# Bounding the number of indirect stores in flight on the GpSimd queue: row scatters and result stores

A Trainium2 kernel in raw Bass, reviewed for correctness before it was run.

## The reference

~~~python
import numpy as np
import jax
import jax.numpy as jnp
def _softmax(x, axis=-1):
    return jax.nn.softmax(x, axis=axis)
def _gelu(x):
    return jax.nn.gelu(x, approximate=True)
def _silu(x):
    return jax.nn.silu(x)
def _sigmoid(x):
    return jax.nn.sigmoid(x)
def _layernorm(x, axis=-1, eps=1e-05):
    m = jnp.mean(x, axis=axis, keepdims=True)
    v = jnp.var(x, axis=axis, keepdims=True)
    return (x - m) / jnp.sqrt(v + eps)
def _scatter_add(tgt, idx, src, axis=0):
    return tgt.at[idx].add(src)
def _segment_sum(src, seg, n):
    return jax.ops.segment_sum(src, seg, n)
kernel_name = 'mk_flamingo_gated_d1_seqx_r8_4a3878'
def setup_inputs(seed: int=0):
    np.random.seed(seed)
    _w = jnp.asarray
    def _rec_inputs():
        import jax
        import jax.numpy as jnp
        _rk = jax.random.key(seed)
        x = -0.0002928 + 1 * jax.random.normal(jax.random.fold_in(_rk, 1), (16, 128, 128), jnp.float32)
        _lenS = 128 - jax.random.randint(jax.random.fold_in(_rk, 7), (16,), 0, max(1, 128 // 4) + 1, jnp.int32)
        _lenS2 = 128 - jax.random.randint(jax.random.fold_in(_rk, 8), (16,), 0, max(1, 128 // 4) + 1, jnp.int32)
        _ctx_1024P = jax.random.normal(jax.random.fold_in(_rk, 11), (16, 16, 128), jnp.float32)
        _ctx_1024c = jax.random.dirichlet(jax.random.fold_in(_rk, 511), 0.3 * jnp.ones((16,), jnp.float32), (16, 128))
        _ctx_1024t = jnp.einsum('bsk,bkd->bsd', _ctx_1024c, _ctx_1024P)
        _ctx_1024t = _ctx_1024t * jax.lax.rsqrt(jnp.mean(jnp.square(_ctx_1024t)) + 1e-12) * 0.953939
        ctx_1024 = -1.39393e-06 + 0.999914 * (_ctx_1024t + 0.3 * jax.random.normal(jax.random.fold_in(_rk, 611), (16, 128, 128), jnp.float32))
        _g = jax.random.normal(jax.random.fold_in(_rk, 9001), (2, 1), jnp.float32)
        _g = jnp.sign(_g) * jnp.maximum(jnp.abs(_g), 1.0) + (_g == 0) * 1.0
        g_xattn = _g[0]
        g_ffn = _g[1]
        return (x, ctx_1024, g_xattn, g_ffn)
    x, ctx_1024, g_xattn, g_ffn = _rec_inputs()
    def _L0_xattn_setup():
        import jax, jax.numpy as jnp
        import numpy as np
        D = 128
        H = 16
        HD = D // H
        SCALE = float(np.sqrt(HD))
        key = jax.random.key(seed)
        ks = jax.random.split(key, 12)
        B, T = (2, 256)
        std = 1.0 / np.sqrt(D)
        return {'query': jax.random.normal(ks[0], (B, T, D), jnp.float32), 'key_': jax.random.normal(ks[1], (B, T, D), jnp.float32), 'value': jax.random.normal(ks[2], (B, T, D), jnp.float32), 'Wq': jax.random.normal(ks[3], (D, D), jnp.float32) * std, 'bq': jax.random.normal(ks[4], (D,), jnp.float32) * std, 'Wk': jax.random.normal(ks[5], (D, D), jnp.float32) * std, 'bk': jax.random.normal(ks[6], (D,), jnp.float32) * std, 'Wv': jax.random.normal(ks[7], (D, D), jnp.float32) * std, 'bv': jax.random.normal(ks[8], (D,), jnp.float32) * std, 'Wo': jax.random.normal(ks[9], (D, D), jnp.float32) * std, 'bo': jax.random.normal(ks[10], (D,), jnp.float32) * std}
    _L0_xattn_all = _L0_xattn_setup()
    _L0_xattn_in = {k: v for k, v in _L0_xattn_all.items() if k in ('Wq', 'bq', 'Wk', 'bk', 'Wv', 'bv', 'Wo', 'bo')}
    del _L0_xattn_all
    def _L0_ffn_setup():
        import jax, jax.numpy as jnp
        import numpy as np
        B, S, D, E, K = (4, 256, 128, 8, 2)
        H = 4 * D
        key = jax.random.key(seed)
        ks = jax.random.split(key, 4)
        sc = lambda n: 1.0 / np.sqrt(n)
        return {'x': jax.random.normal(ks[0], (B, S, D), jnp.float32), 'gate_w': jax.random.normal(ks[1], (D, E), jnp.float32) * sc(D), 'gate_b': jnp.zeros((E,), jnp.float32), 'w1': jax.random.normal(ks[2], (E, D, H), jnp.float32) * sc(D), 'b1': jnp.zeros((E, H), jnp.float32), 'w2': jax.random.normal(ks[3], (E, H, D), jnp.float32) * sc(H), 'b2': jnp.zeros((E, D), jnp.float32)}
    _L0_ffn_all = _L0_ffn_setup()
    _L0_ffn_in = {k: v for k, v in _L0_ffn_all.items() if k in ('gate_w', 'gate_b', 'w1', 'b1', 'w2', 'b2')}
    del _L0_ffn_all
    return {'x': x, 'ctx_1024': ctx_1024, 'g_xattn': g_xattn, 'g_ffn': g_ffn, 'L0_xattn_Wq': _L0_xattn_in['Wq'], 'L0_xattn_bq': _L0_xattn_in['bq'], 'L0_xattn_Wk': _L0_xattn_in['Wk'], 'L0_xattn_bk': _L0_xattn_in['bk'], 'L0_xattn_Wv': _L0_xattn_in['Wv'], 'L0_xattn_bv': _L0_xattn_in['bv'], 'L0_xattn_Wo': _L0_xattn_in['Wo'], 'L0_xattn_bo': _L0_xattn_in['bo'], 'L0_ffn_gate_w': _L0_ffn_in['gate_w'], 'L0_ffn_gate_b': _L0_ffn_in['gate_b'], 'L0_ffn_w1': _L0_ffn_in['w1'], 'L0_ffn_b1': _L0_ffn_in['b1'], 'L0_ffn_w2': _L0_ffn_in['w2'], 'L0_ffn_b2': _L0_ffn_in['b2']}
def reference(x, ctx_1024, g_xattn, g_ffn, L0_xattn_Wq, L0_xattn_bq, L0_xattn_Wk, L0_xattn_bk, L0_xattn_Wv, L0_xattn_bv, L0_xattn_Wo, L0_xattn_bo, L0_ffn_gate_w, L0_ffn_gate_b, L0_ffn_w1, L0_ffn_b1, L0_ffn_w2, L0_ffn_b2):
    import jax
    import jax.numpy as jnp
    def _L0_xattn_ref(query, key_, value, Wq, bq, Wk, bk, Wv, bv, Wo, bo):
        import jax, jax.numpy as jnp
        import numpy as np
        D = 128
        H = 16
        HD = D // H
        SCALE = float(np.sqrt(HD))
        B, Tq, _ = query.shape
        Q = (query @ Wq.T + bq).reshape(B, Tq, H, HD).transpose(0, 2, 1, 3)
        K = (key_ @ Wk.T + bk).reshape(B, -1, H, HD).transpose(0, 2, 1, 3)
        V = (value @ Wv.T + bv).reshape(B, -1, H, HD).transpose(0, 2, 1, 3)
        scores = jnp.einsum('bhqd,bhkd->bhqk', Q, K) / SCALE
        attn = jax.nn.softmax(scores, axis=-1)
        ctx = jnp.einsum('bhqk,bhkd->bhqd', attn, V)
        ctx = ctx.transpose(0, 2, 1, 3).reshape(B, Tq, D)
        return ctx @ Wo.T + bo
    def _L0_ffn_ref(x, gate_w, gate_b, w1, b1, w2, b2):
        import jax, jax.numpy as jnp
        import numpy as np
        B, S, D, E, K = (4, 256, 128, 8, 2)
        H = 4 * D
        Bx, Sx, Dx = x.shape
        n_exp = w1.shape[0]
        logits = jnp.einsum('bsd,de->bse', x, gate_w) + gate_b
        scores = jax.nn.softmax(logits, axis=-1)
        topk_s, topk_i = jax.lax.top_k(scores, K)
        onehot = jax.nn.one_hot(topk_i, n_exp, dtype=scores.dtype)
        dispatch = jnp.einsum('bske,bsk->bse', onehot, topk_s)
        xf = x.reshape(-1, Dx)
        wf = dispatch.reshape(-1, n_exp)
        out = jnp.zeros_like(xf)
        for i in range(n_exp):
            wi = wf[:, i:i + 1]
            h = jax.nn.relu(xf * wi @ w1[i] + b1[i])
            y = h @ w2[i] + b2[i]
            out = jnp.where(wi > 0, y, out)
        return out.reshape(Bx, Sx, Dx)
    x = x + jnp.tanh(g_xattn[0]) * _L0_xattn_ref(_layernorm(x, axis=-1), ctx_1024, ctx_1024, L0_xattn_Wq, L0_xattn_bq, L0_xattn_Wk, L0_xattn_bk, L0_xattn_Wv, L0_xattn_bv, L0_xattn_Wo, L0_xattn_bo)
    x = x + jnp.tanh(g_ffn[0]) * _L0_ffn_ref(_layernorm(x, axis=-1), L0_ffn_gate_w, L0_ffn_gate_b, L0_ffn_w1, L0_ffn_b1, L0_ffn_w2, L0_ffn_b2)
    return x
_drawn_inputs = setup_inputs
def setup_inputs(seed=0):
    import zlib
    import numpy as np
    out = dict(_drawn_inputs(seed))
    spreads = {'L0_ffn_gate_b': (0.0, 0.1), 'L0_ffn_b1': (0.0, 0.1), 'L0_ffn_b2': (0.0, 0.1)}
    factors = {}
    for name, (base, spread) in spreads.items():
        noise = np.random.default_rng([zlib.crc32(name.encode()), seed]).standard_normal(out[name].shape)
        drawn = base * np.exp(spread * noise) if base else spread * noise
        out[name] = jnp.asarray(drawn.astype(out[name].dtype))
    for name, factor in factors.items():
        out[name] = (out[name] * factor).astype(out[name].dtype)
    return out
~~~

## The kernel before

This version passed the check below.

Parts that the change does not touch are left out, as marked.

~~~python
import numpy as np
import concourse.bass as bass
from concourse import mybir
from contextlib import ExitStack
SEQS, QLEN, D = 16, 128, 128
HEADS, HD = 16, 8
EXPERTS, HID = 8, 512
TOKENS = SEQS * QLEN
P = 128
CHUNK = 4
CT = CHUNK * QLEN
CHUNKS = SEQS // CHUNK
PAIRS = HEADS // 2
TERMS = 6
SLOTS = 8
HALVES = 2
ROWS = 64
RING = 2
NPART = 3
VW = HD + 1
VZ = 2 * VW
HC = HID // P
CAP = TOKENS + P
TILES = TOKENS // P + EXPERTS - 1
XW = D + EXPERTS
RW = 144
SCALE_AT, SHIFT_AT, TOKEN_AT = XW, XW + 1, XW + 2
WROW = HID + HC * D + HC
WARM = 10
EPS = 1e-5
EXP_LEAST = -87.33654475
GROUP = CHUNK
GROUPS = SEQS // GROUP
EARLY = -(-((SEQS - GROUP) * QLEN - EXPERTS * (P - 1)) // P)
LATE = TILES - EARLY
FIRST_PACK = (("wk", D), ("bk", 1), ("wq", D), ("bq", 1), ("ident", P), ("bv", 1))
VALUE_PACK = (("wv", D),)
LATE_PACK = (("wo", D), ("wog", EXPERTS), ("gate_w", EXPERTS), ("centre", P), ("wo_rows", D), ("bo_col", 1),
             ("expert_no", EXPERTS), ("region", EXPERTS), ("upto", EXPERTS * EXPERTS), ("tiles_no", TILES),
             ("token_no", SEQS), ("row_no", 1), ("spare", RW))
HALF_PACK = (("identb", P), ("before", P))
ROW_PACK = (("bo", D), ("bog", EXPERTS), ("gate_b", EXPERTS), ("gates", 2))
TERM_PARTS = {"q": (0, 1, 2, 0, 1, 0), "k": (0, 0, 0, 1, 1, 2)}
def build(nc, io):
    fp32, bf16 = mybir.dt.float32, mybir.dt.bfloat16
    i32, u32 = mybir.dt.int32, mybir.dt.uint32
    ALU, ACT, AX = mybir.AluOpType, mybir.ActivationFunctionType, mybir.AxisListType
    ds = bass.ds
    rows_dram = nc.dram_tensor("rows_dram", [EXPERTS * CAP + P, RW], fp32, kind="Internal").ap()
    with ExitStack() as ctx:
        def sb(name, shape, dt=fp32):
            return ctx.enter_context(nc.sbuf_tensor(name, shape, dt))
        def sem(name):
            return ctx.enter_context(nc.semaphore(name))
        packs = {n: sb(f"{n}_pack", [P, sum(w for _, w in fields)], dt)
                 for n, fields, dt in (("first", FIRST_PACK, fp32), ("value", VALUE_PACK, fp32), ("late", LATE_PACK, fp32),
                                       ("half", HALF_PACK, bf16), ("row", ROW_PACK, fp32))}
        def field(pack, fields, name, width=None):
            at = 0
            for n, w in fields:
                if n == name:
                    return packs[pack][:, at:at + (width or w)]
                at += w
        wk, bk, wq, bq, ident, bv = (field("first", FIRST_PACK, n) for n, _ in FIRST_PACK)
        wv = field("value", VALUE_PACK, "wv")
        wox = field("late", LATE_PACK, "wo", XW)
        (_, wog, gate_w, centre, wo_rows, bo_col, expert_no, region, upto, tiles_no, token_no, row_no, spare) = (
            field("late", LATE_PACK, n) for n, _ in LATE_PACK)
        upto = upto.rearrange("p (e f) -> p e f", e=EXPERTS)
        identb, before = (field("half", HALF_PACK, n) for n, _ in HALF_PACK)
        box = field("row", ROW_PACK, "bo", XW)
        _, bog, gate_b, gate_in = (field("row", ROW_PACK, n) for n, _ in ROW_PACK)
        gates = sb("gates", [P, 2])
        junk = sb("junk", [P, 1])
        onesb = sb("onesb", [P, P], bf16)
        gwc = sb("gwc", [P, EXPERTS])
        b2g = sb("b2g", [P, EXPERTS, D])
        x = sb("x", [P, SEQS, XW])
        routed = sb("routed", [P, SEQS, RW])
        ctxT = sb("ctxT", [P, TOKENS])
        stats = sb("stats", [P, SEQS, 6])
        mv = sb("mv", [P, SEQS, 2])
        veps, shift, rstd, power, std = (sb(n, [P, SEQS]) for n in ("veps", "shift", "rstd", "power", "std"))
        stats2 = sb("stats2", [P, SEQS, 6])
        mv2 = sb("mv2", [P, SEQS, 2])
        veps2, rstd2 = sb("veps2", [P, SEQS]), sb("rstd2", [P, SEQS])
        xn = [sb(f"xn{u}", [P, CHUNK, D]) for u in range(RING)]
        xnT = [sb(f"xnT{u}", [P, CT]) for u in range(RING)]
        rest = {n: [sb(f"{n}_rest{u}", [P, CT]) for u in range(RING)] for n in "kq"}
        part = {n: [sb(f"{n}_part{u}", [P, NPART, CT], bf16) for u in range(RING)] for n in "kq"}
        stack = {n: sb(f"{n}_stack", [P, CHUNKS, PAIRS, CT], bf16) for n in "qk"}
        qst, kst = stack["q"], stack["k"]
        vall = sb("vall", [P, SEQS, PAIRS, 2 * VZ])
        smax = [sb(f"smax{u}", [P, 2, PAIRS]) for u in range(2)]
        nmax = [sb(f"nmax{u}", [P, 2, 2, PAIRS], bf16) for u in range(2)]
        nmaxT = [sb(f"nmaxT{u}", [4 * PAIRS, P], bf16) for u in range(2)]
        probs = [sb(f"probs{u}", [P, HALVES, 2, CHUNK, P]) for u in range(2)]
        oT = [sb(f"oT{u}", [P, HALVES, P]) for u in range(2)]
        rsum = [sb(f"rsum{u}", [P, PAIRS, 2]) for u in range(2)]
        heads_out = [sb(f"heads_out{u}", [P, PAIRS, 2, HD]) for u in range(2)]
        headsT = sb("headsT", [P, P])
        E3 = [P, SEQS, EXPERTS]
        logit, top, shifted, escore, hit = (sb(n, E3) for n in ("logit", "top", "shifted", "escore", "hit"))
        found = sb("found", E3, u32)
        best2 = sb("best2", [P, SEQS, 2])
        chosenb = [sb(f"chosenb{g}", [P, GROUP + 1, EXPERTS], bf16) for g in range(GROUPS)]
        apart, lead, pickno, esum, erec, w_a, w_b, weight, place = (
            sb(n, [P, SEQS]) for n in ("apart", "lead", "pickno", "esum", "erec", "w_a", "w_b", "weight", "place"))
        rowpos = sb("rowpos", [P, SEQS], u32)
        count_i = sb("count_i", [P, EXPERTS], i32)
        full, ends, adjust, left, behind = (sb(n, [P, EXPERTS]) for n in ("full", "ends", "adjust", "left", "behind"))
        done = sb("done", [P, EXPERTS + 1])
        tab8 = sb("tab8", [P, EXPERTS, EXPERTS])
        past = sb("past", [P, LATE, EXPERTS])
        tile_e, tile_r, tile_at, tile_end = (sb(n, [P, LATE]) for n in ("tile_e", "tile_r", "tile_at", "tile_end"))
        bases, limit, limit_step = sb("bases", [P, GROUPS, EXPERTS]), sb("limit", [P, EXPERTS + 1]), sb("limit_step", [P, EXPERTS])
        again, token = (sb(n, [P, TILES], i32) for n in ("again", "token"))
        past_limit = sb("past_limit", [P, LATE, EXPERTS])
        first_at = sb("first_at", [P, 1])
        tab = sb("tab", [1, 2 * TILES], i32)
        R, LOADS, FETCH = 6, 12, 4
        assert EARLY < R
        spaces = {n: stack[n][:, :, :, :].rearrange("p c g t -> p (c g t)").bitcast(fp32) for n in "qk"}
        used = {"q": 0, "k": 0}
        def take(n, place_):
            used[place_] += n
            assert used[place_] <= spaces[place_].shape[-1]
            return spaces[place_][:, used[place_] - n:used[place_]]
        wexp = sb("wexp", [P, EXPERTS, WROW])
        w1cur = [take(HID + HC, "q") for u in range(R)]
        rows = [take(RW, "q") for t in range(TILES)]
        scaled = [take(D, "q") for u in range(R)]
        rowsT = [take(P, "q") for u in range(R)]
        hidT = [take(HC * P, "k").rearrange("p (c t) -> p c t", c=HC) for u in range(R)]
        result = [take(D, "k") for t in range(TILES)]
        pairs = [ctx.enter_context(nc.psum_tensor(f"pair{i}", [P, 2 * CT], fp32)) for i in range(3)]
        act_bank, dve_bank = (ctx.enter_context(nc.psum_tensor(f"bank{i}", [P, CT], fp32)) for i in (6, 7))
        bank = [pair[:, k * CT:(k + 1) * CT] for pair in pairs for k in range(2)]
        bank += [act_bank[:, :], dve_bank[:, :]]
        pv_out = act_bank[:, 0:HALVES * P].rearrange("p (t q) -> p t q", t=HALVES)
        heads_turned = act_bank[:, 256:384]
        max_turned = act_bank[0:4 * PAIRS, 384:384 + P // 2].bitcast(bf16)
        pv_turned = dve_bank[:, 0:HALVES * P]
        projected = dve_bank[:, 256:256 + XW]
        gate_x = dve_bank[:, 392:392 + CHUNK * EXPERTS]
        ranks = dve_bank[:, 424:424 + (GROUP + 1) * EXPERTS].rearrange("p (t e) -> p t e", e=EXPERTS)
        s_first, s_wv, s_row, s_half, s_late, s_b2 = (
            sem(f"{n}_loaded") for n in ("first_pack", "value_pack", "row_pack", "half_pack", "late_pack", "b2_rows"))
        s_xin = [sem(f"x_{c}_loaded") for c in range(CHUNKS)]
        s_cin = [sem(f"ctx_{c}_loaded") for c in range(CHUNKS)]
        s_slots = [sem(f"other_slots_{c}_filled") for c in range(CHUNKS)]
        s_clear = {n: sem(f"{n}_stack_cleared") for n in "kq"}
        s_ones, s_vzero, s_azero = sem("ones_ready"), sem("v_columns_ready"), sem("act_bank_cleared")
        s_gates, s_spare = sem("gates_ready"), sem("spare_stored")
        s_veps, s_rstd, s_shift1 = sem("variance_plus_eps_ready"), sem("rstd_ready"), sem("row_shift_and_std_ready")
        s_xn = {e: sem(f"xn_ready_by_{e}") for e in ("act", "dve", "pool")}
        s_xt, s_xtc = sem("xn_transposed"), sem("xnT_ready")
        s_proj, s_high, s_rest, s_mid, s_low = (
            {n: sem(f"{n}_{what}") for n in "kq"} for what in ("projected", "high_ready", "rest_ready", "middle_ready", "low_ready"))
        s_stack = {n: [sem(f"{n}_stack_{c}_filled") for c in range(CHUNKS)] for n in "kq"}
        s_v, s_vc = sem("v_projected"), sem("v_ready")
        s_gwp, s_gwc, s_gox, s_wog = (sem(n) for n in ("gate_centred", "gwc_ready", "gate_products_ready", "wog_ready"))
        s_xgp, s_xg, s_xb = sem("x_gate_products_ready"), sem("x_gate_ready"), sem("x_plus_bias_ready")
        s_pool, s_chain = sem("pool_own_order"), sem("dve_own_order")
        s_s1, s_mx, s_nm, s_mt, s_mtc = (sem(n) for n in (
            "score_halves_ready", "maxima_halves_taken", "max_split", "max_transposed", "max_copied"))
        s_mrow = [sem(f"max_rows_stored_{u}") for u in range(4)]
        s_s2, s_exp, s_pv, s_ot, s_ott = (sem(n) for n in (
            "shifted_halves_ready", "probs_halves_ready", "pv_done", "pv_evacuated", "pv_transposed"))
        s_rs, s_norm, s_ht, s_htc, s_wo, s_x1 = (sem(n) for n in (
            "sums_inverted", "heads_normalised", "heads_transposed", "headsT_ready", "output_projected", "x1_ready"))
        s_st2, s_ag2, s_veps2, s_rstd2 = (sem(n) for n in ("x1_stats_ready", "x1_moments_ready", "x1_veps_ready", "x1_rstd_ready"))
        s_shift, s_gexp, s_oh, s_rank, s_routed = (sem(n) for n in (
            "gate_logits_shifted", "gate_exp_ready", "choice_ready", "ranks_ready", "row_places_ready"))
        s_scat, s_scat_last = sem("first_rows_scattered"), sem("last_rows_scattered")
        s_base = sem("next_group_bases_ready")
        s_token = sem("tokens_found")
        s_again = sem("rows_read_again_marked")
        s_taba, s_tabb = sem("early_table_ready"), sem("late_table_ready")
        s_tile = [sem(f"tile_loaded_{u}") for u in range(LOADS)]
        s_out = sem("results_stored")
        s_wexp, s_b2g, s_w1 = sem("expert_weights_loaded"), sem("b2_gated"), sem("w1_in_place")
        s_z, s_tt, s_ttc, s_up, s_ra, s_rv, s_down, s_xb2, s_res = (sem(n) for n in (
            "rows_scaled", "rows_transposed", "rowsT_ready", "hidden_ready", "relu_by_act", "relu_by_dve",
            "expert_out_ready", "rows_with_b2_ready", "result_ready"))
        class Order:
            def __init__(self, eng, s):
                self.eng, self.sem, self.n, self.at = eng, s, 0, {}
            def after(self, ins):
                self.mark(ins, None)
                self.eng.wait_ge(self.sem, self.n)
            def mark(self, ins, what):
                self.n += 1
                ins.then_inc(self.sem, 1)
                self.at[what] = self.n
            def need(self, what):
                self.eng.wait_ge(self.sem, self.at[what])
        def wait(eng, s, value):
            if value > 0:
                eng.wait_ge(s, value)
# ... lines 201 to 206 left out
        ALL_STACK = 16 * TERMS
        LAG_MT, LAG_S2, LAG_PV, LAG_HT = 1, 3, 4, 5
        ACT_ROWS = 2
        FRONT_K, FRONT_Q, FRONT_G = {2: 2, 6: 3}, {3: 2, 7: 3}, {4: 2, 8: 3}
        ROUTE, PLACE = {9: 0, 13: 1}, {11: 0}
# ... lines 212 to 235 left out
        late_sums = bank[2 * home["shifted", SEQS - 1, 0]][:, 0:HALVES * P].rearrange("p (t q) -> p t q", t=HALVES)
        late_ranks = bank[2 * home["shifted", SEQS - 1, 0] + 1][:, 0:(GROUP + 1) * EXPERTS].rearrange("p (t e) -> p t e", e=EXPERTS)
        last_turned = bank[2 * home["shifted", SEQS - 1, 1]][:, 0:HALVES * P]
        last_projected = bank[2 * home["shifted", SEQS - 1, 1] + 1][:, 0:XW]
# ... lines 240 to 248 left out
        def group(g):
            return slice(g * GROUP, (g + 1) * GROUP)
        def out_place(t):
            if t < EARLY - 1:
# ... lines 253 to 256 left out
        def _(sp):
# ... lines 258 to 293 left out
                sp.dma_start(b2g[:, :, :].rearrange("p e d -> p (e d)"), io["b2"].to_broadcast([P, EXPERTS * D])).then_inc(s_b2, 16)
                sp.wait_ge(s_late, 16)
                fronts = rows_dram[0:EXPERTS * CAP, :].rearrange("(e r) w -> r e w", r=CAP)[0:P]
                sp.dma_start(fronts, spare.unsqueeze(1).to_broadcast([P, EXPERTS, RW])).then_inc(s_spare, 16)
                sp.dma_start(rows_dram[EXPERTS * CAP:EXPERTS * CAP + P, :], spare).then_inc(s_spare, 16)
            later = {2: lambda: fill("k", 2, 0), 3: lambda: fill("q", 2, 0), 4: lambda: fill_lower("k", 2),
                     5: lambda: fill_lower("q", 2), 6: lambda: (fill("k", 3, 0), slots(3)), 7: lambda: fill("q", 3, 0),
                     8: lambda: fill_lower("k", 3), 9: lambda: fill_lower("q", 3), 10: padding}
            for m in range(ACT_ROWS, SEQS):
                c, u = seq_of(m)
                sp.wait_ge(s_mtc, m + 1)
                sp.dma_start(qst[6:P:32, c, :, u], nmaxT[m % 2][:, :]).then_inc(s_mrow[m % 4], 16)
                if m in later:
                    later[m]()
                if m >= SEQS - EXPERTS:
                    e = m - (SEQS - EXPERTS)
                    sp.dma_start(wexp[:, e, :], io["wexp"][e * P:(e + 1) * P, :]).then_inc(s_wexp, 16)
            def load_tile(t):
                first = sp.value_load(tab[0:1, TILES + t:TILES + t + 1], min_val=0, max_val=EXPERTS * CAP)
                wait(sp, s_z, t - FETCH + 1)
                sp.dma_start(rows[t], rows_dram[ds(first, P), :]).then_inc(s_tile[t % LOADS], 16)
            sp.wait_ge(s_taba, 1)
            sp.wait_ge(s_scat, 16 * (SEQS - GROUP))
            for t in range(EARLY):
                load_tile(t)
            sp.wait_ge(s_tabb, 1)
            sp.wait_ge(s_spare, 32)
            sp.wait_ge(s_scat_last, 16 * GROUP)
            for t in range(EARLY, TILES):
                load_tile(t)
            sp.wait_ge(s_out, 16 * TILES)
        @block.gpsimd
        def _(pool):
            order = Order(pool, s_pool)
            G = nc.gpsimd
            order.after(G.memset(power[:, :], -0.5))
            G.memset(kst[:, 0].rearrange("p g t -> p (g t)").bitcast(fp32), 0.0).then_inc(s_clear["k"], 1)
            G.memset(vall[:, :, :, VW:VZ + VW], 0.0)
            G.memset(vall[:, :, :, VZ + VW + HD:2 * VZ], 1.0)
            G.memset(vall[:, :, :, HD:VW], 1.0).then_inc(s_vzero, 1)
            def powers(c):
                pool.wait_ge(s_veps, c + 1)
                G.tensor_tensor(rstd[:, chunk(c)], veps[:, chunk(c)], power[:, chunk(c)], ALU.pow).then_inc(s_rstd, 1)
                pool.wait_ge(s_rstd, c + 1)
                order.after(G.tensor_tensor(shift[:, chunk(c)], mv[:, chunk(c), 0], rstd[:, chunk(c)], ALU.mult))
                order.after(G.tensor_scalar(shift[:, chunk(c)], shift[:, chunk(c)], -1.0, 0.0, ALU.mult, ALU.add))
                G.tensor_tensor(std[:, chunk(c)], veps[:, chunk(c)], rstd[:, chunk(c)], ALU.mult).then_inc(s_shift1, 1)
            def normalise(c):
                wait(pool, s_xt, c - RING + 1)
                for b in range(CHUNK):
                    at = c * CHUNK + b
                    ins = G.tensor_scalar(xn[c % RING][:, b, :], x[:, at, 0:D], rstd[:, at:at + 1], shift[:, at:at + 1],
                                          ALU.mult, ALU.add)
                ins.then_inc(s_xn["pool"], 1)
            def lower_parts(n, c):
                pool.wait_ge(s_rest[n], c + 1)
                if c >= RING:
                    pool.wait_ge(s_stack[n][c - RING], ALL_STACK)
                order.after(G.tensor_copy(part[n][c % RING][:, 1, :], rest[n][c % RING][:, :]))
                G.tensor_tensor(part[n][c % RING][:, 2, :], rest[n][c % RING][:, :], part[n][c % RING][:, 1, :], ALU.subtract)\
                 .then_inc(s_low[n], 1)
            def add_bias(c):
                if c == 0:
                    pool.wait_ge(s_gates, 1)
                    pool.wait_ge(s_wog, 1)
                    order.after(G.tensor_tensor(box, box, gates[:, 0:1].to_broadcast([P, XW]), ALU.mult))
                pool.wait_ge(s_xg, c + 1)
                G.tensor_tensor(x[:, chunk(c), :], x[:, chunk(c), :], box.unsqueeze(1).to_broadcast([P, CHUNK, XW]), ALU.add)\
                 .then_inc(s_xb, 1)
            def powers2(g):
                pool.wait_ge(s_veps2, g + 1)
                G.tensor_tensor(rstd2[:, group(g)], veps2[:, group(g)], power[:, group(g)], ALU.pow).then_inc(s_rstd2, 1)
            def scatter(seqs):
                for t in seqs:
                    pool.wait_ge(s_routed, t // GROUP + 1)
                    pool.indirect_dma_start(rows_dram, bass.IndirectOffsetOnAxis(ap=rowpos[:, t:t + 1], axis=0),
                                            routed[:, t, :], None).then_inc(s_scat if t < SEQS - GROUP else s_scat_last, 16)
            def split_max(n):
                pool.wait_ge(s_mx, HALVES * (n + 1))
                wait(pool, s_mt, n - 1)
                order.after(G.tensor_copy(nmax[n % 2][:, :, 0, :], smax[n % 2][:, :, :]))
                G.tensor_tensor(nmax[n % 2][:, :, 1, :], smax[n % 2][:, :, :], nmax[n % 2][:, :, 0, :], ALU.subtract)\
                 .then_inc(s_nm, 1)
            def gate_b2():
                pool.wait_ge(s_b2, 16)
                G.tensor_scalar(b2g[:, :, :].rearrange("p e d -> p (e d)"), b2g[:, :, :].rearrange("p e d -> p (e d)"),
                                gates[:, 1:2], 0.0, ALU.mult, ALU.add).then_inc(s_b2g, 1)
            powers(0)
            powers(1)
            normalise(1)
            lower_parts("k", 1)
            powers(2)
            lower_parts("q", 1)
            split_max(0)
            powers(3)
            split_max(1)
            normalise(2)
            split_max(2)
            add_bias(0)
            split_max(3)
            lower_parts("k", 2)
            split_max(4)
            lower_parts("q", 2)
            split_max(5)
            normalise(3)
            split_max(6)
            add_bias(1)
            split_max(7)
            lower_parts("k", 3)
            split_max(8)
            lower_parts("q", 3)
            powers2(0)
            split_max(9)
            add_bias(2)
            split_max(10)
            add_bias(3)
            split_max(11)
            split_max(12)
            gate_b2()
            powers2(1)
            split_max(13)
            scatter((0, 1))
            split_max(14)
            scatter((2,))
            split_max(15)
            scatter((3,))
            powers2(2)
            scatter((4, 5, 6, 7, 8, 9, 10, 11))
            powers2(3)
            scatter((12, 13, 14, 15))
            def find_tokens(t):
                if t == EARLY:
                    pool.wait_ge(s_again, 1)
                pool.wait_ge(s_tile[t % LOADS], 16 * (t // LOADS + 1))
                G.tensor_tensor(token[:, t:t + 1], rows[t][:, TOKEN_AT:TOKEN_AT + 1].bitcast(i32), again[:, t:t + 1], ALU.add)\
                 .then_inc(s_token, 1)
            find_tokens(0)
            for t in range(TILES):
                if t + 1 < TILES:
                    find_tokens(t + 1)
                pool.wait_ge(s_token, t + 1)
                pool.wait_ge(s_res, t + 1)
                pool.indirect_dma_start(io["out"], bass.IndirectOffsetOnAxis(ap=token[:, t:t + 1].bitcast(u32), axis=0), result[t], None,
                                        bounds_check=TOKENS - 1, oob_is_err=False).then_inc(s_out, 16)
        @block.scalar
        def _(act):
            A = nc.scalar.activation
            act.dma_start(packs["first"][:, :], io["first"]).then_inc(s_first, 16)
            act.dma_start(ctxT[:, 0:CT], io["ctxT"][:, 0:CT]).then_inc(s_cin[0], 16)
            act.wait_ge(s_ones, 1)
            A(junk[:, :], onesb[:, 0:1], ACT.Exp)
            act.dma_start(packs["value"][:, :], io["value"]).then_inc(s_wv, 16)
            act.dma_start(packs["late"][:, :], io["late"]).then_inc(s_late, 16)
            act.dma_start(packs["row"][:, :], io["row"].to_broadcast([P, packs["row"].shape[1]])).then_inc(s_row, 16)
            act.dma_start(packs["half"][:, :], io["half"]).then_inc(s_half, 16)
            act.wait_ge(s_first, 16)
            def high(n, c):
                act.wait_ge(s_proj[n], c + 1)
                if c >= RING:
                    act.wait_ge(s_stack[n][c - RING], ALL_STACK)
                A(part[n][c % RING][:, 0, :], front_bank(n, c), ACT.Identity, bias=bk if n == "k" else bq)\
                    .then_inc(s_high[n], 1)
            def middle(n):
                act.wait_ge(s_rest[n], 1)
                A(part[n][0][:, 1, :], rest[n][0][:, :], ACT.Copy).then_inc(s_mid[n], 1)
            def turn_out(c):
                act.wait_ge(s_xt, c + 1)
                wait(act, s_xg, c - RING + 1)
                A(xnT[c % RING][:, :], turned_bank(c), ACT.Copy).then_inc(s_xtc, 1)
            def values(c):
                act.wait_ge(s_v, c + 1)
                for r in range(2):
                    at = r * (VZ + VW)
                    ins = A(vall[:, chunk(c), :, at:at + HD].rearrange("p b j d -> p (b j) d"),
                            value_bank(c).rearrange("p (m r d) -> p m r d", r=2, d=HD)[:, :, r, :], ACT.Copy)
                ins.then_inc(s_vc, 1)
            high("k", 0)
            act.wait_ge(s_shift1, 1)
            act.wait_ge(s_xin[0], 16)
            A(xn[0][:, 3, :], x[:, 3, 0:D], ACT.Identity, bias=shift[:, 3:4], scale=rstd[:, 3:4]).then_inc(s_xn["act"], 1)
            middle("k")
            turn_out(0)
            high("q", 0)
            middle("q")
            high("k", 1)
            act.wait_ge(s_vzero, 1)
            values(0)
            act.wait_ge(s_row, 16)
            A(gates[:, :], gate_in, ACT.Tanh).then_inc(s_gates, 1)
            turn_out(1)
            high("q", 1)
            values(1)
            act.wait_ge(s_late, 16)
            act.wait_ge(s_vc, 2)
            A(act_bank[:, :].rearrange("p (k d) -> p k d", d=P), spare[:, 0:P].unsqueeze(1).to_broadcast([P, CHUNK, P]), ACT.Copy)\
                .then_inc(s_azero, 1)
            def exponent(s, t):
                if t == 0:
                    wait(act, s_pv, s - 1)
                act.wait_ge(s_s2, HALVES * s + t + 1)
                A(probs[s % 2][:, t].rearrange("p h g q -> p (h g q)"), pairs[home["shifted", s, t]][:, :], ACT.Exp,
                  scale=HD ** -0.5).then_inc(s_exp, 1)
            def gate_exp(g):
                act.wait_ge(s_shift, g + 1)
                A(escore[:, group(g), :], shifted[:, group(g), :], ACT.Exp).then_inc(s_gexp, 1)
            def copy_max(m, turned=max_turned):
                wait(act, s_mrow[m % 4], 16 * (m // 4))
                if m >= 2:
                    act.wait_ge(s_mrow[(m - 2) % 4], 16 * ((m - 2) // 4 + 1))
                A(nmaxT[m % 2][:, :], turned, ACT.Copy).then_inc(s_mtc, 1)
            def copy_sums(v, out=pv_out):
                wait(act, s_ott, v - 1)
                A(oT[v % 2][:, :, :], out, ACT.Copy).then_inc(s_ot, 1)
            def copy_heads(h, turned=heads_turned):
                wait(act, s_wo, h)
                A(headsT[:, :], turned, ACT.Identity, bias=bv).then_inc(s_htc, 1)
            for n in range(SEQS):
                q, m, s, v, h = items(n)
# ... lines 512 to 569 left out
            def scale_rows(t):
                act.wait_ge(s_tile[t % LOADS], 16 * (t // LOADS + 1))
                wait(act, s_tt, t - R + 1)
                A(scaled[t % R], rows[t][:, 0:D], ACT.Identity, bias=rows[t][:, SHIFT_AT:SHIFT_AT + 1],
                  scale=rows[t][:, SCALE_AT:SCALE_AT + 1]).then_inc(s_z, 1)
            def turn_rows(t):
                act.wait_ge(s_tt, t + 1)
                wait(act, s_up, t - R + 1)
                A(rowsT[t % R], bank[0][:, 0:P], ACT.Copy).then_inc(s_ttc, 1)
            def relu(t):
                act.wait_ge(s_up, t + 1)
                wait(act, s_down, t - R + 1)
                for c in range(HC if t < EARLY else HC - 1):
                    ins = A(hidT[t % R][:, c, :], bank[1 + t % 2][:, c * P:(c + 1) * P], ACT.Relu,
# ... lines 584 to 602 left out
        def _(dve):
            order = Order(dve, s_chain)
            V = nc.vector
            V.memset(onesb[:, :], 1.0).then_inc(s_ones, 1)
            V.memset(qst[:, 0].rearrange("p g t -> p (g t)").bitcast(fp32), 0.0).then_inc(s_clear["q"], 1)
            for g in range(GROUPS):
                V.memset(chosenb[g][:, GROUP, :], 0.0)
            V.memset(done[:, EXPERTS:EXPERTS + 1], 0.0)
            V.memset(again[:, 0:EARLY], 0)
# ... lines 612 to 622 left out
            def take_rest(n, c):
                dve.wait_ge(s_high[n], c + 1)
                wait(dve, s_low[n], c - RING + 1)
                V.scalar_tensor_tensor(out=rest[n][c % RING][:, :], in0=front_bank(n, c), scalar=bk if n == "k" else bq,
                                       in1=part[n][c % RING][:, 0, :], op0=ALU.add, op1=ALU.subtract).then_inc(s_rest[n], 1)
# ... lines 628 to 662 left out
            def maxima(q, t):
                if t == 0:
                    wait(dve, s_nm, q - 1)
                dve.wait_ge(s_s1, HALVES * q + t + 1)
                V.reduce_max(smax[q % 2][:, :, CHUNK * t:CHUNK * (t + 1)],
# ... lines 668 to 675 left out
            def second_veps(g):
                dve.wait_ge(s_ag2, GROUP * (g + 1))
                V.tensor_scalar(veps2[:, group(g)], mv2[:, group(g), 1], EPS, None, ALU.add).then_inc(s_veps2, 1)
            GE = [P, GROUP, EXPERTS]
# ... lines 680 to 691 left out
            def sort_logits(g):
                order.need("logit")
                for t in range(g * GROUP, (g + 1) * GROUP):
                    ins = V.max(top[:, t, :], logit[:, t, :])
                order.mark(ins, "top")
# ... lines 697 to 701 left out
            def find_experts(g):
                order.need("top")
                for t in range(g * GROUP, (g + 1) * GROUP):
                    ins = V.max_index(found[:, t, :], top[:, t, :], logit[:, t, :])
                order.mark(ins, "found")
# ... lines 707 to 725 left out
            def mark_choice(g):
                order.need("pick")
                V.tensor_tensor(chosenb[g][:, 0:GROUP, :], all_rows(expert_no), wide(pickno[:, group(g)]), ALU.is_equal)\
                 .then_inc(s_oh, 1)
            def sum_scores(g):
# ... lines 731 to 774 left out
            def add_bases(g, ranks=ranks):
                of = group(g)
                order.mark(V.tensor_tensor(hit[:, of, :], ranks[:, 0:GROUP, :], all_rows(base(g)), ALU.add), "hit")
                V.tensor_tensor(base(g + 1), ranks[:, GROUP, :], base(g), ALU.add).then_inc(s_base, 1)
            def keep_chosen(g):
                of = group(g)
                order.need("hit")
                order.mark(V.tensor_tensor(hit[:, of, :], hit[:, of, :], chosenb[g][:, 0:GROUP, :], ALU.mult), "hit")
            def sum_places(g):
                of = group(g)
# ... lines 785 to 842 left out
            def weighted_heads(v, out=pv_turned):
                turned = by_head(out)
                wait(dve, s_norm, v - 1)
                V.reciprocal(rsum[v % 2][:, :, :], turned[:, :, :, HD]).then_inc(s_rs, 1)
                dve.wait_ge(s_rs, v + 1)
                wait(dve, s_ht, v - 1)
                V.tensor_tensor(heads_out[v % 2][:, :, :, :], turned[:, :, :, 0:HD],
                                rsum[v % 2][:, :, :].unsqueeze(3).to_broadcast([P, PAIRS, 2, HD]), ALU.mult).then_inc(s_norm, 1)
# ... lines 851 to 1002 left out
            def copy_w1(t, e):
                wait(dve, s_up, t - R + 1)
                wait(dve, s_ra, t - R + 1)
                V.tensor_copy(w1cur[t % R], wexp[:, ds(e, 1), HC * D:WROW].rearrange("p a w -> p (a w)")).then_inc(s_w1, 1)
            def add_b2(t, e):
# ... lines 1008 to 1024 left out
            AHEAD = 2
# ... lines 1026 to 1043 left out
        def _(pe):
            M, T = nc.tensor.matmul, nc.tensor.transpose
# ... lines 1046 to 1085 left out
            gate_of_x(0, bank[7][:, 64:96])
            pe.wait_ge(s_xn["pool"], 1)
            turn_x(1)
            keep_warm(3)
# ... lines 1090 to 1137 left out
            def rank(g, ranks=ranks):
                pe.wait_ge(s_oh, g + 1)
                M(ranks, before, chosenb[g][:, :, :], start=True, stop=False)
                for b in range(GROUP):
                    ins = M(ranks[:, b + 1:, :], onesb[:, :], chosenb[g][:, b:b + 1, :].to_broadcast([P, GROUP - b, EXPERTS]),
                            start=False, stop=b == GROUP - 1)
                ins.then_inc(s_rank, 1)
            def weigh_values(v, pv_out=pv_out):
# ... lines 1146 to 1167 left out
            for n in range(SEQS):
# ... lines 1169 to 1172 left out
                if m is not None or v is not None or h is not None:
                    if n == LAG_MT:
                        pe.wait_ge(s_azero, 1)
                    wait(pe, s_ot, n - LAG_PV)
                    wait(pe, s_mtc, n - LAG_MT)
                    wait(pe, s_htc, n - LAG_HT)
                if v is not None:
                    weigh_values(v)
# ... lines 1181 to 1192 left out
                if n in FRONT_K:
                    c = FRONT_K[n]
                    pair_free(("k", c, 0))
                    project_k(c)
                    pe.wait_ge(s_xn["pool"], c)
                    turn_x(c)
                if n in FRONT_Q:
# ... lines 1200 to 1203 left out
                if v is not None or h is not None or n in FRONT_G or n in PLACE:
                    pe.wait_ge(s_vc, 2)
                    wait(pe, s_norm, n - LAG_PV)
                    wait(pe, s_x1, n - LAG_HT)
                    wait(pe, s_xg, len([k for k in FRONT_G if k < n]) + 2)
                    wait(pe, s_base, len([k for k in PLACE if k < n]))
                if v is not None:
                    turn_sums(v)
# ... lines 1212 to 1263 left out
            def turn_rows(t):
                pe.wait_ge(s_z, t + 1)
                wait(pe, s_ttc, t)
                T(bank[0][:, 0:P], scaled[t % R], ident).then_inc(s_tt, 1)
            def up(t):
                pe.wait_ge(s_ttc, t + 1)
                pe.wait_ge(s_w1, t + 1)
                wait(pe, s_ra, t - 1)
                wait(pe, s_rv, t - 1 - EARLY)
                for c in range(HC):
                    out = bank[1 + t % 2][:, c * P:(c + 1) * P] if t < EARLY or c < HC - 1 else bank[3 + t % 2][:, 0:P]
# ... lines 1275 to 1295 left out
def kernel(x, ctx_1024, g_xattn, g_ffn, L0_xattn_Wq, L0_xattn_bq, L0_xattn_Wk, L0_xattn_bk, L0_xattn_Wv, L0_xattn_bv,
# ... lines 1297 to 1311 left out
    values = {
# ... lines 1313 to 1319 left out
        "expert_no": np.tile(e.astype(f), (P, 1)), "region": np.tile((e * CAP + P).astype(f), (P, 1)),
        "upto": np.tile((e[None, :] <= e[:, None]).astype(f).reshape(1, -1), (P, 1)),
        "tiles_no": np.tile(np.arange(TILES, dtype=f), (P, 1)),
# ... lines 1323 to 1335 left out
    for name, v in arrays.items():
        v = np.ascontiguousarray(v)
        feed[f"in_{name}"] = v
        io[name] = nc.dram_tensor(f"in_{name}", v.shape, mybir.dt.from_np(v.dtype), kind="ExternalInput").ap()
    io["out"] = nc.dram_tensor("out", [TOKENS, D], mybir.dt.float32, kind="ExternalOutput").ap()
# ... lines 1341 to 1344 left out
~~~

## The change

The GpSimd queue issues two families of indirect stores: routed rows into `rows_dram`, and finished tiles into the output. The change adds a constant `FLYING = 2` and makes each store wait until the store two places earlier has been counted on its completion semaphore. At most two such stores should then be outstanding, which limits descriptor pressure on the software queue. The waits reuse the existing counters `s_scat` and `s_out`, and the last group of scatters stays unthrottled.

~~~diff
--- before.py
+++ after.py
@@ -118,8 +118,9 @@
         past_limit = sb("past_limit", [P, LATE, EXPERTS])
         first_at = sb("first_at", [P, 1])
         tab = sb("tab", [1, 2 * TILES], i32)
         R, LOADS, FETCH = 6, 12, 4
+        FLYING = 2
         assert EARLY < R
         spaces = {n: stack[n][:, :, :, :].rearrange("p c g t -> p (c g t)").bitcast(fp32) for n in "qk"}
         used = {"q": 0, "k": 0}
         def take(n, place_):
@@ -365,8 +366,10 @@
                 G.tensor_tensor(rstd2[:, group(g)], veps2[:, group(g)], power[:, group(g)], ALU.pow).then_inc(s_rstd2, 1)
             def scatter(seqs):
                 for t in seqs:
                     pool.wait_ge(s_routed, t // GROUP + 1)
+                    if t < SEQS - GROUP:
+                        wait(pool, s_scat, 16 * (t - FLYING + 1))
                     pool.indirect_dma_start(rows_dram, bass.IndirectOffsetOnAxis(ap=rowpos[:, t:t + 1], axis=0),
                                             routed[:, t, :], None).then_inc(s_scat if t < SEQS - GROUP else s_scat_last, 16)
             def split_max(n):
                 pool.wait_ge(s_mx, HALVES * (n + 1))
@@ -432,8 +435,9 @@
                 if t + 1 < TILES:
                     find_tokens(t + 1)
                 pool.wait_ge(s_token, t + 1)
                 pool.wait_ge(s_res, t + 1)
+                wait(pool, s_out, 16 * (t - FLYING + 1))
                 pool.indirect_dma_start(io["out"], bass.IndirectOffsetOnAxis(ap=token[:, t:t + 1].bitcast(u32), axis=0), result[t], None,
                                         bounds_check=TOKENS - 1, oob_is_err=False).then_inc(s_out, 16)
         @block.scalar
         def _(act):
~~~

## The check

The check is the build for the chip, then a run in the instruction-level simulator with its race detector on. The run must end, and the outputs must be finite and agree with the reference within bounds. The ways it can end:

A. it passes
B. a data race: two accesses to the same memory (SBUF, PSUM or DRAM) that nothing orders, a PSUM bank conflict among them
C. a semaphore race: a wait that different increments can meet, or an increment or clear that is not ordered with a wait and can change what the wait sees
D. deadlock or hang: instructions wait on each other for ever, whether the build finds the cycle, the simulator stops, or the run times out
E. NaN or inf turns up in an output or on the way
F. wrong values: finite, but they differ from the reference by more than the check allows
G. a read of memory that was never written or still holds another tile's data, or an access out of bounds
H. the build refuses the kernel: no space, an operand or instruction that the hardware rules do not allow, or a check of the builder such as low-precision accumulation
I. the chip stops the program with an error

## The review, before the run

The change touches only the Pool program. It adds waits and no new data access, so the questions are whether each wait can be met, what it proves, and whether anything else moved.

**Scope and names.** `FLYING` is defined in `build` beside `R, LOADS, FETCH`. `wait` skips values that are not positive, so t = 0 and t = 1 add no wait in either loop. No operand, shape or dtype changed. Safe for the build.

**Deadlock, scatters.** Before scatter t (t = 2..11) the wait asks for 16*(t-1), and t stores worth 16*t have already been issued by Pool itself. The largest is t = 11: wait 160, issued 176. Those stores depend on nothing later in Pool's stream. Scatters 0, 1 and 2 sit between `split_max(13)`, `split_max(14)` and `split_max(15)`, so Pool may stall there for a DMA latency, but no cycle arises. The SP wait `sp.wait_ge(s_scat, 16 * (SEQS - GROUP))` still asks for all 192.

**Deadlock, results.** TILES = 16 + 8 - 1 = 23 and EARLY = 5. At t = 22 the wait is 336, with 22 * 16 = 352 issued. `find_tokens(t + 1)` runs before the wait and needs only `s_tile`. SP's `load_tile` waits on `s_z`, not on `s_out`. Safe.

**Data.** `routed[:, t, :]`, `rowpos`, `result[t]` and `token[:, t:t+1]` each have a slot per trip and are not reused, so the added waits guard no buffer. Reads of `rows_dram` remain behind the full count 192 on `s_scat`, and those for t >= EARLY also behind 64 on `s_scat_last` and 32 on `s_spare`. Values, NaN exposure and bounds are as before.

**What the waits prove.** This is the place that deserves the least trust. Take scatter t = 2. Scatters 0 and 1 were issued back to back with no wait between them, and both carry `.then_inc(s_scat, 16)`. Pool then waits for `s_scat >= 16`. The possible total is 32, so 16 can come from store 0, from store 1, or from part of each.

The Trainium skill's page "DMA: Bandwidth & Descriptors" says that stores on one queue are not ordered in completion. It also says a threshold below the full outstanding count can be met by a later DMA's engine increments, and it prescribes one semaphore per in-flight slot.

The same holds at every later trip. At t = 3 the wait is 32 with 48 issued. The wait at t = 2 did not establish that store 0 was finished, so the ambiguity is carried forward. The wait always sits exactly one store below what has been issued. The `s_out` loop repeats the pattern from t = 2: wait 16 with 32 issued. `s_res` and `s_token` order the issue of those stores, not their completion.

The surrounding code avoids this form. `s_tile[t % LOADS]` and `s_mrow[m % 4]` rotate semaphores so that a wait names one transfer. `s_scat` and `s_scat_last` are split so that late scatters cannot fill the early count. Before the change, the visible waits on `s_scat` and `s_out` were for their whole totals, 192 and 368, which no subset of stores can reach.

A detector that checks which increments can satisfy a wait should object at the wait for 16 on `s_scat`, the first one executed. `FLYING = 1` would have been unambiguous, since each wait would equal everything issued. Alternating two semaphores by t % 2 would also repair it. The version passes only if the detector treats completions on one software queue as ordered.

Chances: A 12%, B 3%, C 80%, D 2%, E 0.5%, F 1%, G 0.5%, H 0.5%, I 0.5%.

Forecast: C

## The result

The version failed with a semaphore race.

~~~text
SemaphoreRace: Pool (I-717) waits for semaphore $191 first_rows_scattered >= 16, which can be met by Pool (I-704) (incremented it to 16) and also by Pool (I-708) (incremented it to 32): on hardware the wait may pass after either.
~~~

## The repair

A later version passed the same check. Against the failing version:

~~~diff
--- before.py
+++ after.py
@@ -167,25 +167,25 @@
             "score_halves_ready", "maxima_halves_taken", "max_split", "max_transposed", "max_copied"))
         s_mrow = [sem(f"max_rows_stored_{u}") for u in range(4)]
         s_s2, s_exp, s_pv, s_ot, s_ott = (sem(n) for n in (
             "shifted_halves_ready", "probs_halves_ready", "pv_done", "pv_evacuated", "pv_transposed"))
         s_rs, s_norm, s_ht, s_htc, s_wo, s_x1 = (sem(n) for n in (
             "sums_inverted", "heads_normalised", "heads_transposed", "headsT_ready", "output_projected", "x1_ready"))
         s_st2, s_ag2, s_veps2, s_rstd2 = (sem(n) for n in ("x1_stats_ready", "x1_moments_ready", "x1_veps_ready", "x1_rstd_ready"))
         s_shift, s_gexp, s_oh, s_rank, s_routed = (sem(n) for n in (
             "gate_logits_shifted", "gate_exp_ready", "choice_ready", "ranks_ready", "row_places_ready"))
-        s_scat, s_scat_last = sem("first_rows_scattered"), sem("last_rows_scattered")
+        s_scat, s_scat_last = [sem(f"first_rows_scattered_{u}") for u in range(FLYING)], sem("last_rows_scattered")
         s_base = sem("next_group_bases_ready")
         s_token = sem("tokens_found")
         s_again = sem("rows_read_again_marked")
         s_taba, s_tabb = sem("early_table_ready"), sem("late_table_ready")
         s_tile = [sem(f"tile_loaded_{u}") for u in range(LOADS)]
-        s_out = sem("results_stored")
+        s_out = [sem(f"results_stored_{u}") for u in range(FLYING)]
         s_wexp, s_b2g, s_w1 = sem("expert_weights_loaded"), sem("b2_gated"), sem("w1_in_place")
         s_z, s_tt, s_ttc, s_up, s_ra, s_rv, s_down, s_xb2, s_res = (sem(n) for n in (
             "rows_scaled", "rows_transposed", "rowsT_ready", "hidden_ready", "relu_by_act", "relu_by_dve",
             "expert_out_ready", "rows_with_b2_ready", "result_ready"))
         class Order:
             def __init__(self, eng, s):
                 self.eng, self.sem, self.n, self.at = eng, s, 0, {}
             def after(self, ins):
                 self.mark(ins, None)
@@ -308,27 +308,29 @@
                     later[m]()
                 if m >= SEQS - EXPERTS:
                     e = m - (SEQS - EXPERTS)
                     sp.dma_start(wexp[:, e, :], io["wexp"][e * P:(e + 1) * P, :]).then_inc(s_wexp, 16)
             def load_tile(t):
                 first = sp.value_load(tab[0:1, TILES + t:TILES + t + 1], min_val=0, max_val=EXPERTS * CAP)
                 wait(sp, s_z, t - FETCH + 1)
                 sp.dma_start(rows[t], rows_dram[ds(first, P), :]).then_inc(s_tile[t % LOADS], 16)
             sp.wait_ge(s_taba, 1)
-            sp.wait_ge(s_scat, 16 * (SEQS - GROUP))
+            for u in range(FLYING):
+                sp.wait_ge(s_scat[u], 16 * len(range(u, SEQS - GROUP, FLYING)))
             for t in range(EARLY):
                 load_tile(t)
             sp.wait_ge(s_tabb, 1)
             sp.wait_ge(s_spare, 32)
             sp.wait_ge(s_scat_last, 16 * GROUP)
             for t in range(EARLY, TILES):
                 load_tile(t)
-            sp.wait_ge(s_out, 16 * TILES)
+            for u in range(FLYING):
+                sp.wait_ge(s_out[u], 16 * len(range(u, TILES, FLYING)))
         @block.gpsimd
         def _(pool):
             order = Order(pool, s_pool)
             G = nc.gpsimd
             order.after(G.memset(power[:, :], -0.5))
             G.memset(kst[:, 0].rearrange("p g t -> p (g t)").bitcast(fp32), 0.0).then_inc(s_clear["k"], 1)
             G.memset(vall[:, :, :, VW:VZ + VW], 0.0)
             G.memset(vall[:, :, :, VZ + VW + HD:2 * VZ], 1.0)
             G.memset(vall[:, :, :, HD:VW], 1.0).then_inc(s_vzero, 1)
@@ -362,21 +364,21 @@
                 G.tensor_tensor(x[:, chunk(c), :], x[:, chunk(c), :], box.unsqueeze(1).to_broadcast([P, CHUNK, XW]), ALU.add)\
                  .then_inc(s_xb, 1)
             def powers2(g):
                 pool.wait_ge(s_veps2, g + 1)
                 G.tensor_tensor(rstd2[:, group(g)], veps2[:, group(g)], power[:, group(g)], ALU.pow).then_inc(s_rstd2, 1)
             def scatter(seqs):
                 for t in seqs:
                     pool.wait_ge(s_routed, t // GROUP + 1)
                     if t < SEQS - GROUP:
-                        wait(pool, s_scat, 16 * (t - FLYING + 1))
+                        wait(pool, s_scat[t % FLYING], 16 * (t // FLYING))
                     pool.indirect_dma_start(rows_dram, bass.IndirectOffsetOnAxis(ap=rowpos[:, t:t + 1], axis=0),
-                                            routed[:, t, :], None).then_inc(s_scat if t < SEQS - GROUP else s_scat_last, 16)
+                                            routed[:, t, :], None).then_inc(s_scat[t % FLYING] if t < SEQS - GROUP else s_scat_last, 16)
             def split_max(n):
                 pool.wait_ge(s_mx, HALVES * (n + 1))
                 wait(pool, s_mt, n - 1)
                 order.after(G.tensor_copy(nmax[n % 2][:, :, 0, :], smax[n % 2][:, :, :]))
                 G.tensor_tensor(nmax[n % 2][:, :, 1, :], smax[n % 2][:, :, :], nmax[n % 2][:, :, 0, :], ALU.subtract)\
                  .then_inc(s_nm, 1)
             def gate_b2():
                 pool.wait_ge(s_b2, 16)
                 G.tensor_scalar(b2g[:, :, :].rearrange("p e d -> p (e d)"), b2g[:, :, :].rearrange("p e d -> p (e d)"),
@@ -430,21 +432,21 @@
                 pool.wait_ge(s_tile[t % LOADS], 16 * (t // LOADS + 1))
                 G.tensor_tensor(token[:, t:t + 1], rows[t][:, TOKEN_AT:TOKEN_AT + 1].bitcast(i32), again[:, t:t + 1], ALU.add)\
                  .then_inc(s_token, 1)
             find_tokens(0)
             for t in range(TILES):
                 if t + 1 < TILES:
                     find_tokens(t + 1)
                 pool.wait_ge(s_token, t + 1)
                 pool.wait_ge(s_res, t + 1)
-                wait(pool, s_out, 16 * (t - FLYING + 1))
+                wait(pool, s_out[t % FLYING], 16 * (t // FLYING))
                 pool.indirect_dma_start(io["out"], bass.IndirectOffsetOnAxis(ap=token[:, t:t + 1].bitcast(u32), axis=0), result[t], None,
-                                        bounds_check=TOKENS - 1, oob_is_err=False).then_inc(s_out, 16)
+                                        bounds_check=TOKENS - 1, oob_is_err=False).then_inc(s_out[t % FLYING], 16)
         @block.scalar
         def _(act):
             A = nc.scalar.activation
             act.dma_start(packs["first"][:, :], io["first"]).then_inc(s_first, 16)
             act.dma_start(ctxT[:, 0:CT], io["ctxT"][:, 0:CT]).then_inc(s_cin[0], 16)
             act.wait_ge(s_ones, 1)
             A(junk[:, :], onesb[:, 0:1], ACT.Exp)
             act.dma_start(packs["value"][:, :], io["value"]).then_inc(s_wv, 16)
             act.dma_start(packs["late"][:, :], io["late"]).then_inc(s_late, 16)
~~~

## Why

**The lines.** The first of the two added waits is the one the tool reports:

`wait(pool, s_scat, 16 * (t - FLYING + 1))`

Each scatter for t below 12 ends in `.then_inc(s_scat if t < SEQS - GROUP else s_scat_last, 16)`, so all twelve add to one semaphore.

**The arithmetic.** With `FLYING = 2` the wait value is 0 at t = 1, which `wait` skips, and 16 at t = 2. No other wait on `s_scat` asks for 16: later trips ask for 32 to 160, and SP asks for 192. The reported wait, I-717 for 16, is therefore the one at t = 2.

Pool's order there is `scatter((0, 1))`, `split_max(14)`, `scatter((2,))`. Two scatters have been issued by then, and nothing has waited for either to complete. They are the only increments of `s_scat` issued before the wait, so they are I-704 and I-708.

In the simulated run one brought the count to 16 and the other to 32. Nothing orders the two completions, so the value 16 does not say which store is finished. The wait is meant to mean "scatter 0 has landed", and it can pass after scatter 1 instead.

Later trips have the same form: trip t asks for 16 * (t - 1) when 16 * t have been issued. The wait on `s_out` uses the same formula with the same constant, and at its t = 2 asks for 16 with 32 issued. The tool named only the first case.

**What the repair does.** `s_scat` and `s_out` become lists of `FLYING` semaphores. Store t increments entry `t % FLYING` and first waits on that entry for `16 * (t // FLYING)`.

- Scatter 2 waits for 16 on entry 0, where only scatter 0 has been issued.
- Scatter 11 waits for 80 on entry 1, where scatters 1, 3, 5, 7 and 9 give exactly 80.
- Result store 22 waits for 176 on entry 0, where eleven earlier stores give exactly 176.

Each of Pool's waits now asks for everything issued so far on its semaphore. No proper subset of those stores can meet it, and the next store on that semaphore is not issued until it passes. This is a cure and not a silencing: passing now proves that the store two places back has completed.

**Lines that only follow.** SP's two final waits must change because the names are now lists. The per-entry totals are 96 and 96 for the scatters, and 192 and 176 for the results. They sum to the old 192 and 368. Those old waits asked for the full total, stood in the version that passed, and were not the fault. `s_scat_last` is untouched and has no intermediate wait.

**What is not settled.** No run shows the `s_out` wait reported by itself, or the scatter half repaired alone. The same count makes the second report very likely (not run). Setting `FLYING = 1` with the single semaphores would also make every wait equal to all that was issued, at the cost of one store in flight (not run).

## On a chip

The wait could pass early on a chip: the Trainium skill's page "DMA: Bandwidth & Descriptors" says a shared semaphore's count can be filled by a later DMA's engine completions while an earlier DMA has not fully landed. The 16 at t = 2 could then be made of parts of both stores, and three stores be in flight. In this code no wrong data follows from that, because `routed[:, t, :]` and `result[t]` have a place per trip and SP still waits for the full totals. The harm found by reading is that the bound of two may not hold; no chip run is shown.

## The review in hindsight

The review named the fault and the letter. The deciding step was to set each wait against what had been issued, not only against what could meet it: "The wait always sits exactly one store below what has been issued." Checking that the count could be reached closed the deadlock question. Asking which increments could reach it opened the right one.

It also predicted the first reported place, the wait for 16 on `s_scat`, and one of its suggested repairs, two semaphores alternating by t % 2, is the one that passed.

Two sentences are loose. The first is "Scatters 0 and 1 were issued back to back with no wait between them". The loop does place `pool.wait_ge(s_routed, t // GROUP + 1)` between them. At t = 1 it asks for 1, which was already met at t = 0, and it concerns routing and not completion of a store. The second says that `find_tokens(t + 1)` "needs only `s_tile`"; at t = EARLY it also waits on `s_again`, as it did before the change. The conclusions stand.

## What to carry to other kernels

When a change limits how many DMAs are in flight, compare each wait with the total already issued on that semaphore. If the wait is lower and the outstanding DMAs are not ordered among themselves, the count cannot say which one finished. Give each in-flight slot its own semaphore, so that every wait asks for all that has been issued on it, and split the final totals to match. A wait for the full total on a shared counter can stay sound while an intermediate wait on the same counter is a race.
